# A change to a kernel

A Trainium2 kernel in raw Bass. Each change is traced through the code before it is run; then its result is given, and at the end why.

## The inputs

From the reference program:

~~~python
kernel_name = 'mk_perceiver_d1_seqx_r2_d4f21a'
~~~

The reference program's inputs, by name, type and shape:

~~~text
x: float32 [1, 512, 512]
ctx_768: float32 [1, 8192, 384]
L0_xattn_Wq: float32 [512, 512]
L0_xattn_bq: float32 [512]
L0_xattn_Wk: float32 [384, 512]
L0_xattn_bk: float32 [512]
L0_xattn_Wv: float32 [384, 512]
L0_xattn_bv: float32 [512]
L0_xattn_Wo: float32 [512, 512]
L0_xattn_bo: float32 [512]
L0_attn_Wq: float32 [512, 512]
L0_attn_Wk: float32 [512, 512]
L0_attn_Wv: float32 [512, 512]
L0_attn_Wo: float32 [512, 512]
L0_ffn_gate_w: float32 [512, 8]
L0_ffn_gate_b: float32 [8]
L0_ffn_w1: float32 [8, 512, 2048]
L0_ffn_b1: float32 [8, 2048]
L0_ffn_w2: float32 [8, 2048, 512]
L0_ffn_b2: float32 [8, 512]
~~~

## The kernel

This version passes the check below. Parts that the changes do not touch are left out, as marked.

~~~python
import numpy as np
import concourse.bass as bass
from concourse import mybir
from contextlib import ExitStack
F32 = mybir.dt.float32
F32R = mybir.dt.float32r
I32 = mybir.dt.int32
ALU = mybir.AluOpType
ACT = mybir.ActivationFunctionType
AX = mybir.AxisListType
P = 128
T, C, CK = 512, 512, 384
N = 8192
H, D = 16, 32
NT = T // P
NC = C // P
NK = CK // P
G, HG = NC, P // D
EPS = 1e-5
E, HID = 8, 2048
KB = 512
NB = N // KB
CB = KB // P
U = G * CB
RING = 8
WARM = 34
SP = 3
def bank(ps, i, n=512):
    return ps[:, i * 512:i * 512 + n]
def next_place(nc):
    return (nc.sbuf_base + 31) // 32 * 32
class Stage:
    pass
class LayerNorm:
    def __init__(self, s, ctx, name="ln"):
        nc = s.nc
        self.ps, self.eps, self.ident = s.ps, s.eps, s.ident
        self.stats, self.mv, self.std, self.rstd = \
            [ctx.enter_context(nc.sbuf_tensor(name + "_" + n, shape, F32))
             for n, shape in (("stats", [P, NT, 6]), ("mv", [P, NT, 2]), ("std", [P, NT]), ("rstd", [P, NT]))]
        (self.stats_done, self.mv_done, self.std_done, self.rstd_done, self.xn_done, self.turned, self.dve_kept,
         self.act_kept) = \
            [ctx.enter_context(nc.semaphore(name + "_" + n))
             for n in ("stats_done", "mv_done", "std_done", "rstd_done", "xn_done", "turned", "dve_kept", "act_kept")]
    def vector_moments(self, dve, before, src, tile=None):
        tiles = range(NT) if tile is None else (tile,)
        for t in tiles:
            dve.bn_stats(self.stats[:, t, :], src[:, t, :]).then_inc(self.stats_done, 1)
        for t in tiles:
            dve.wait_ge(self.stats_done, before * NT + t + 1)
            dve.bn_aggr(self.mv[:, t, :], self.stats[:, t, :]).then_inc(self.mv_done, 1)
# ... lines 52 to 60 stand in the diff
                              ALU.subtract, ALU.mult).then_inc(self.xn_done, 1)
    def tensor_turn(self, pe, before, src):
        for t in range(NT):
            pe.wait_ge(self.xn_done, before * NT + t + 1)
            for k in range(NC):
                last = pe.transpose(self.ps[:, k * 512 + t * P:k * 512 + t * P + P], src[:, t, k * P:k * P + P],
                                    self.ident[:, :])
                if t == NT - 1:
                    last.then_inc(self.turned, 1)
    def vector_keep(self, dve, before, dst):
        for k in range(0, NC, 2):
            dve.wait_ge(self.turned, before * NC + k + 1)
            dve.tensor_copy(dst[:, k, :], bank(self.ps, k)).then_inc(self.dve_kept, 1)
    def scalar_keep(self, act, before, dst):
        for k in range(1, NC, 2):
            act.wait_ge(self.turned, before * NC + k + 1)
            act.copy(dst[:, k, :], bank(self.ps, k)).then_inc(self.act_kept, 1)
    def wait_kept(self, eng, before):
        eng.wait_ge(self.dve_kept, (before + 1) * NC // 2)
        eng.wait_ge(self.act_kept, (before + 1) * NC // 2)
def cross_attention(s, d, wide, oacc, x1):
    nc, ps = s.nc, s.ps
    outer = ExitStack()
    with outer:
        def sb(ctx, name, shape, dt=F32):
            return ctx.enter_context(nc.sbuf_tensor(name, shape, dt))
        def sem(ctx, name):
            return ctx.enter_context(nc.semaphore(name))
        qs = wide[:, :, :].rearrange("p (j g) t -> p j g t", j=HG)
        qf = x1
        wk = [sb(outer, f"wk_{x}", [P, NK, C], F32R) for x in "hl"]
        wv = [sb(outer, f"wv_{x}", [P, NK, C], F32R) for x in "hl"]
        dacc_at = next_place(nc)
        dacc = sb(outer, "den_acc", [P, G, HG, T])
        ctxT = d["ctxT"].rearrange("(k p) n -> p k n", p=P)
        with ExitStack() as ctx:
            ks = sb(ctx, "k_stack", [P, 2, HG, KB], F32R)
            khl = sb(ctx, "k_split", [P, 2, KB], F32R)
            early = sb(ctx, "early", [P, 2])
            vb = sb(ctx, "v", [P, CB, G, P])
            ch = [sb(ctx, f"ctx_h{i}", [P, NK, KB], F32R) for i in range(2)]
            cl_at = next_place(nc)
            cl = [sb(ctx, f"ctx_l{i}", [P, NK, KB], F32R) for i in range(2)]
            pr_at = next_place(nc)
            pr = [sb(ctx, f"probs{i}", [P, HG, T]) for i in range(RING - 1)] + [x1]
            names = ("ctx_loaded", "ch_done", "cl_done", "v_made", "k_made", "v_kept", "kh_kept", "kl_kept",
                     "sa_ready", "sb_ready", "ea_done", "eb_done", "pv_done", "o_kept", "den_added")
            (ctx_loaded, ch_done, cl_done, v_made, k_made, v_kept, kh_kept, kl_kept,
             sa_ready, sb_ready, ea_done, eb_done, pv_done, o_kept, den_added) = \
                [sem(ctx, n) for n in names]
            k_stacked = [sem(ctx, f"k_stacked{g}") for g in range(G)]
            names = ("x_in", "ctx0_in", "wv_in", "wk_in", "wq_in_q_out", "small_in", "consts", "w_high", "w_low",
                     "q_done", "q_copied", "q_split", "q_stacked_pool", "q_stacked_first",
                     "q_stacked_second", "ident_in")
            (x_in, ctx0_in, wv_in, wk_in, wq_in_q_out, small_in, consts, w_high, w_low,
             q_done, q_copied, q_split, q_stacked_pool, q_stacked_first, q_stacked_second, ident_in) = \
# ... lines 117 to 120 left out
            x, xn = [at(n, [P, NT, C], s.wide_at + i * size) for i, n in enumerate(("x_in", "xn1"))]
# ... lines 122 to 131 left out
            with nc.Block() as block:
# ... lines 133 to 151 left out
                def stack_q(eng, g, n, done):
                    eng.wait_ge(q_split, g + n)
                    for j in range(HG):
                        for half in range(2):
                            src = (qh, ql)[half][g // 2][D * j:D * j + D, g % 2:g % 2 + n, :].bitcast(F32)
                            eng.dma_start(qs[64 * half:64 * half + 64, j, g:g + n, :].bitcast(F32)
                                          .rearrange("p g t -> p (g t)"),
                                          src.rearrange("p g t -> p (g t)").unsqueeze(1).broadcast_to([D, 2, n * T]))\
                               .then_inc(done, 16)
                @block.sync
                def _(sp):
                    def load(b, par):
                        sp.wait_ge(k_made, b * G - G)
                        src = ctxT[:, :, bass.ds(b * KB, KB)]
                        sp.dma_start(craw[par], src).then_inc(ctx_loaded, 16)
# ... lines 167 to 195 left out
                def _(pool):
                    pool.memset(s.eps[:, :], EPS).then_inc(consts, 1)
                    pool.memset(s.ones[:, :], 1.0).then_inc(consts, 1)
                    pool.wait_ge(s.ln.xn_done, NT)
# ... lines 200 to 219 left out
                def _(pe):
# ... lines 221 to 280 left out
                    s.ln.tensor_turn(pe, 0, xn)
                    pe.wait_ge(wq_in_q_out, 16)
                    s.ln.wait_kept(pe, 0)
# ... lines 284 to 337 left out
                def _(act):
# ... lines 339 to 346 left out
                    def keep_kh(b, g):
# ... lines 348 to 351 left out
                        act.activation(k_halves(m)[:, 0, :], bank(ps, 7), ACT.Identity,
                                       bias=s.bk[:, g:g + 1]).then_inc(kh_kept, 1)
# ... lines 354 to 365 left out
                    act.activation(early[:, 0:1], s.eps[:, :], ACT.Sqrt)
                    s.ln.scalar_roots(act, 0)
# ... lines 368 to 372 left out
                    s.ln.scalar_keep(act, 0, xnT)
                    act.wait_ge(wv_in, 16)
                    act.copy(wv[0][:, :, :], wv_raw).then_inc(w_high, 1)
                    act.activation(early[:, 1:2], s.eps[:, :], ACT.Exp)
# ... lines 377 to 418 left out
                def _(dve):
# ... lines 420 to 434 left out
                    s.ln.vector_moments(dve, 0, x)
                    s.ln.vector_normalise(dve, 0, x, xn)
# ... lines 437 to 439 left out
                    s.ln.vector_keep(dve, 0, xnT)
# ... lines 441 to 499 left out
def general_keys_values(s, d, kT_d, v_d, even):
    nc, ps = s.nc, s.ps
    with ExitStack() as ctx:
        def sb(name, shape, dt=F32):
            return ctx.enter_context(nc.sbuf_tensor(name, shape, dt))
# ... lines 505 to 512 left out
        with nc.Block() as block:
# ... lines 514 to 544 left out
            def _(act):
                with act.Fori(0, NB) as b:
                    act.wait_ge(stored, b * 32 + 32)
                    for g in range(G):
                        act.wait_ge(k_made, b * G + g + 1)
                        act.activation(kb[:, g, :], bank(ps, g), ACT.Identity, bias=s.bk[:, g:g + 1])\
# ... lines 551 to 558 left out
def general_heads(s, d, kT_d, v_d, even, oacc):
# ... lines 560 to 563 left out
    with ExitStack() as ctx:
        def sb(name, shape, dt=F32):
            return ctx.enter_context(nc.sbuf_tensor(name, shape, dt))
# ... lines 567 to 580 left out
        with nc.Block() as block:
# ... lines 582 to 632 left out
            def _(act):
                with act.Fori(0, H) as h:
                    with act.Fori(0, NT) as t:
                        r = h * NT + t
                        act.wait_ge(max_done, r + 1)
                        act.activation(sc[:, :], sc[:, :], ACT.Exp, bias=nmx[:, 0:1], accum_out=den[:, 0:1])\
                           .then_inc(e_done, 1)
            @block.vector
            def _(dve):
                dve.memset(flag[:, :], 1.0).then_inc(step, 1)
                with dve.Fori(0, H) as h:
                    with dve.Fori(0, NT) as t:
# ... lines 645 to 659 left out
                        then(6, dve.reciprocal(rden[:, :], den[:, :]))
# ... lines 661 to 683 left out
def sums(act, s, layer, g, junk, den, rden, junk_free):
    at = (layer * G + g) * 3
    for i, src in enumerate((den, rden)):
        if 2 * g + i:
            act.wait_ge(junk_free, 2 * g + i)
        act.activation(junk[:, :], src, ACT.Copy, accum_out=s.sums[:, at + i:at + i + 1]).then_inc(junk_free, 1)
# ... lines 690 to 693 left out
def test_and_output(s, d, oacc, dacc, x_out):
    nc, ps = s.nc, s.ps
    with ExitStack() as ctx:
        def sb(name, shape, dt=F32):
            return ctx.enter_context(nc.sbuf_tensor(name, shape, dt))
        def sem(name):
            return ctx.enter_context(nc.semaphore(name))
# ... lines 701 to 715 left out
        with nc.Block() as block:
# ... lines 717 to 757 left out
            def _(dve):
                for g in range(G):
                    dve.wait_ge(den_made, g + 1)
                    dve.reciprocal(rden[:, g, :], bank(ps, g)).then_inc(rec_done, 1)
                    dve.wait_ge(rec_done, g + 1)
                    divide(dve, s, 0, g, on[:, g, :], oacc[:, g, :], rden[:, g, :]).then_inc(div_done, 1)
                for t in range(NT):
# ... lines 765 to 768 left out
                    s.ln.vector_moments(dve, 1, x_out, t)
            @block.scalar
            def _(act):
                act.activation(junk[:, 0:1], s.eps[:, :], ACT.Sqrt).then_inc(root_ready, 1)
                act.wait_ge(root_ready, 1)
                for g in range(G):
                    act.wait_ge(div_done, g + 1)
                    act.activation(on[:, g, :], on[:, g, :], ACT.Identity, bias=s.bv[:, g:g + 1])\
# ... lines 777 to 781 left out
def cross_output(s, d, oacc, x_out):
    nc, ps = s.nc, s.ps
    with ExitStack() as ctx:
        def sb(name, shape, dt=F32):
            return ctx.enter_context(nc.sbuf_tensor(name, shape, dt))
# ... lines 787 to 792 left out
        with nc.Block() as block:
# ... lines 794 to 814 left out
            def _(act):
                for g in range(G):
                    act.activation(oacc[:, g, :], oacc[:, g, :], ACT.Identity, bias=s.bv[:, g:g + 1])\
# ... lines 818 to 823 left out
def self_attention(s, d, x, x_out, bad):
    nc, ps = s.nc, s.ps
    with ExitStack() as ctx:
        def sb(name, shape, dt=F32):
            return ctx.enter_context(nc.sbuf_tensor(name, shape, dt))
        def sem(name):
            return ctx.enter_context(nc.semaphore(name))
# ... lines 831 to 840 left out
        xn = sb("xn2", [P, NT, C])
# ... lines 842 to 866 left out
        def stack_q(eng, g):
            eng.wait_ge(ql_done, g + 2)
            for j in range(HG):
                for first, part, copies in ((32, qh, 2), (96, ql, 1)):
                    src = part[D * j:D * j + D, g:g + 2, :].bitcast(F32).rearrange("p g t -> p (g t)")
                    if copies > 1:
                        src = src.unsqueeze(1).broadcast_to([D, copies, 2 * T])
                    eng.dma_start(qs[first:first + D * copies, j, g:g + 2, :].bitcast(F32)
                                  .rearrange("p g t -> p (g t)"), src).then_inc(q_in[g // 2], 16)
# ... lines 876 to 884 left out
        with nc.Block() as block:
# ... lines 886 to 899 left out
            def _(pool):
# ... lines 901 to 904 left out
                pool.wait_ge(s.ln.xn_done, 2 * NT)
# ... lines 906 to 915 left out
            def _(pe):
                s.ln.tensor_turn(pe, 1, xn)
# ... lines 918 to 1000 left out
                        for m, (o, wo) in enumerate(((oTh, woh), (oTh, wol), (oTl, woh))):
                            last = pe.matmul(bank(ps, t), o[:, g, t * P:t * P + P], wo[:, g, :],
                                             start=(g == 0 and m == 0), stop=(g == G - 1 and m == 2))
                        if g == G - 1:
                            last.then_inc(y_made, 1)
                pe.wait_ge(min_done, 1)
                pe.matmul(ps[:, 4 * 512:4 * 512 + 1], s.ones[:, :], okm[:, :], start=True, stop=True)\
                  .then_inc(sum_made, 1)
            @block.vector
            def _(dve):
                s.ln.vector_normalise(dve, 1, x, xn)
                for k in range(NC):
                    dve.wait_ge(xh_kept, k + 1)
                    dve.tensor_tensor(xnT[1][:, k, :], bank(ps, k), xnT[0][:, k, :].bitcast(F32), ALU.subtract)\
                       .then_inc(xl_kept, 1)
                for g in range(G):
                    n = 2 * g + (NT if g >= 2 else 0)
                    dve.wait_ge(proj, n + 1)
                    dve.tensor_scalar(qf[:, g, :], bank(ps, 2 * g), float(D) ** -0.5, None, ALU.mult)\
                       .then_inc(q_step, 1)
                    dve.wait_ge(q_step, 2 * g + 1)
                    dve.tensor_copy(qh[:, g, :], qf[:, g, :]).then_inc(q_step, 1)
                    dve.wait_ge(q_step, 2 * g + 2)
                    dve.tensor_tensor(ql[:, g, :], qf[:, g, :], qh[:, g, :].bitcast(F32), ALU.subtract)\
                       .then_inc(ql_done, 1)
                    dve.wait_ge(k_step, g + 1)
                    dve.tensor_tensor(khl[:, 1, g, :], bank(ps, 2 * g + 1), khl[:, 0, g, :].bitcast(F32),
                                      ALU.subtract).then_inc(kl_done, 1)
                def finish(g):
                    dve.wait_ge(den_kept, g + 1)
                    if g >= 2:
                        dve.wait_ge(junk_free, g - 1)
                    dve.reciprocal(rden[g % 2][:, :], den[g % 2][:, :]).then_inc(r_done, 1)
                    dve.wait_ge(r_done, g + 1)
                    dve.wait_ge(o_made, g + 1)
                    divide(dve, s, 1, g, oT[:, g, :], bank(ps, 6), rden[g % 2][:, :]).then_inc(o_kept, 1)
                    dve.wait_ge(oh_kept, g + 1)
                    dve.tensor_tensor(oTl[:, g, :], oT[:, g, :], oTh[:, g, :].bitcast(F32), ALU.subtract)\
                       .then_inc(ol_kept, 1)
                dve.wait_ge(causal_in, 16)
                for g in range(G - 1):
                    finish(g)
                finish(G - 1)
                for t in range(NT):
                    dve.wait_ge(y_made, t + 1)
                    dve.tensor_tensor(x_out[:, t, :], x[:, t, :], bank(ps, t), ALU.add).then_inc(x_done, 1)
                    dve.wait_ge(x_done, t + 1)
                    s.ln.vector_moments(dve, 2, x_out, t)
                    if t == 0:
                        dve.wait_ge(junk_free, G)
                        dve.wait_ge(den_kept, G)
                        dve.wait_ge(o_kept, G)
                        dve.tensor_tensor(fine[:, :], s.sums[:, :], limit[:, 0, :], ALU.mult).then_inc(fine_done, 1)
                        dve.wait_ge(fine_done, 1)
                        dve.tensor_tensor(fine[:, :], fine[:, :], limit[:, 1, :], ALU.is_le).then_inc(fine_done, 1)
                        dve.wait_ge(fine_done, 2)
# ... lines 1057 to 1062 stand in the diff
                s.ln.scalar_roots(act, 1)
                act.copy(wh[0][:, :, :], w[0][:, :, :]).then_inc(wh_done, 1)
                act.copy(wh[1][:, :, :], w[1][:, :, :]).then_inc(wh_done, 1)
                for k in range(NC):
                    act.wait_ge(s.ln.turned, NC + k + 1)
                    act.copy(xnT[0][:, k, :], bank(ps, k)).then_inc(xh_kept, 1)
                act.copy(wh[2][:, :, :], w[2][:, :, :]).then_inc(wh_done, 1)
                act.activation(junk[:, 0:1], s.eps[:, :], ACT.Exp)
                for g in range(2):
                    act.wait_ge(proj, 2 * g + 2)
                    act.copy(khl[:, 0, g, :], bank(ps, 2 * g + 1)).then_inc(k_step, 1)
                for t in range(NT):
                    act.wait_ge(proj, 4 + t + 1)
                    act.copy(v[:, t, :], bank(ps, t)).then_inc(v_kept, 1)
                for g in range(2, G):
                    act.wait_ge(proj, NT + 2 * g + 2)
                    act.copy(khl[:, 0, g, :], bank(ps, 2 * g + 1)).then_inc(k_step, 1)
                def keep_den(g):
                    act.wait_ge(den_made, g + 1)
                    if g >= 2:
                        act.wait_ge(r_done, g - 1)
                    at = (G + g) * 3
                    act.activation(den[g % 2][:, :], bank(ps, 7), ACT.Copy,
                                   accum_out=s.sums[:, at:at + 1]).then_inc(den_kept, 1)
                def keep_oh(g):
                    act.wait_ge(o_kept, g + 1)
                    act.copy(oTh[:, g, :], oT[:, g, :]).then_inc(oh_kept, 1)
                def sum_reciprocal(g):
                    act.wait_ge(r_done, g + 1)
                    if g:
                        act.wait_ge(junk_free, g)
                    at = (G + g) * 3 + 1
                    act.activation(junk[:, :], rden[g % 2][:, :], ACT.Copy,
                                   accum_out=s.sums[:, at:at + 1]).then_inc(junk_free, 1)
                for h in range(H):
                    act.wait_ge(s_made, h + 1)
                    if h >= 2 * HG:
                        act.wait_ge(o_made, h // HG - 1)
                    act.activation(pr[h // HG % 2][:, h % HG, :], ps[:, 1536 * (h % 2):1536 * (h % 2) + TOT], ACT.Exp)\
                       .then_inc(e_done, 1)
                    if h == HG - 1:
                        act.copy(woh[:, :, :], w[3][:, :, :]).then_inc(wh_done, 1)
                    if h % HG == 2 and h > HG:
                        keep_den(h // HG - 1)
                    if h % HG == 1 and h > 2 * HG:
                        keep_oh(h // HG - 2)
                        sum_reciprocal(h // HG - 2)
                keep_den(G - 1)
# ... lines 1111 to 1116 stand in the diff
    nc, ps = s.nc, s.ps
    with ExitStack() as ctx:
        def sb(name, shape, dt=F32):
            return ctx.enter_context(nc.sbuf_tensor(name, shape, dt))
        def sem(name):
            return again(s, name)
        w = s.w
        ln = LayerNorm(s, ctx, "lng")
        w_again = sem("Gw_again")
        strip = sb("Gstrip", [P, T])
        qs = sb("Gq_stack_s", [P, HG, G, T], F32R)
        ks = sb("Gk_stack_s", [P, HG, G, T], F32R)
        v = sb("Gv_s", [P, NT, C])
        qh, ql = sb("Gqh_s", [P, G, T], F32R), sb("Gql_s", [P, G, T], F32R)
        khl = sb("Gkhl_s", [P, 2, G, T], F32R)
        early = ctx.enter_context(ExitStack())
        def eb(name, shape, dt=F32):
            return early.enter_context(nc.sbuf_tensor(name, shape, dt))
        xn_at = next_place(nc)
        xn = eb("Gxn2", [P, NT, C])
        qf = nc.alloc_sbuf_tensor_at("Gqf_s", [P, G, T], F32, offset=xn_at)
        xnT = [eb(f"GxnT2_{i}", [P, NC, T], F32R) for i in "hl"]
        wh = [eb(f"Gw{n}_high", [P, NC, C], F32R) for n in "qkv"]
        wl = [nc.alloc_sbuf_tensor_at(f"Gw{n}_low", [P, NC, C], F32R, offset=s.wide_at + 4 * i * NC * C)
              for i, n in enumerate("qkv")]
        wh_done, wl_done, xh_kept, xl_kept = [sem("G" + n) for n in ("wh_done_s", "wl_done_s", "xh_kept", "xl_kept")]
        strip_in = sem("Gstrip_in")
        first = [0, P, 512, 1024]
        width = [P * (t + 1) for t in range(NT)]
        kept = [sum(width[:t]) for t in range(NT)]
        tot = sum(width)
        tfirst = [0, 1024, 512, 512 + 256]
        twidth = [T - P * c for c in range(NT)]
        tkept = [sum(twidth[:c]) for c in range(NT)]
        proj = sem("Gs_proj")
        q_step, k_step, ql_done, kl_done = [sem("G" + n) for n in ("q_step", "k_step_s", "ql_done", "kl_done_s")]
        v_kept = sem("Gv_kept_s")
        q_in = [sem(f"Gq_in{g}") for g in range(G // 2)]
        k_in = [sem(f"Gk_in{g}") for g in range(G // 2)]
        bias_done, s_made, m_done, nm_done, e_done, r_done, n_done, np_done = \
            [sem("G" + n) for n in ("bias_done", "s_made", "m_done", "nm_done", "e_done", "r_done", "n_done", "np_done")]
        t_made, t_kept_a, t_kept_d, o_made, o_kept, y_made, x_done = \
            [sem("G" + n) for n in ("t_made", "t_kept_a", "t_kept_d", "o_made_s", "o_kept_s", "y_made_s", "x_done_s")]
        def stack_q(eng, g):
            eng.wait_ge(ql_done, g + 2)
            for j in range(HG):
                for half, part in enumerate((qh, ql)):
                    src = part[D * j:D * j + D, g:g + 2, :].bitcast(F32).rearrange("p g t -> p (g t)")
                    eng.dma_start(qs[64 * half:64 * half + 64, j, g:g + 2, :].bitcast(F32)
                                  .rearrange("p g t -> p (g t)"),
                                  src.unsqueeze(1).broadcast_to([D, 2, 2 * T])).then_inc(q_in[g // 2], 16)
        def stack_k(eng, g):
            eng.wait_ge(kl_done, g + 2)
            for j in range(HG):
                for half in range(2):
                    eng.dma_start(ks[64 * half:64 * half + 64, j, g:g + 2, :].bitcast(F32)
                                  .rearrange("p g t -> p (g t)"),
                                  khl[D * j:D * j + D, :, g:g + 2, :].bitcast(F32)
                                  .rearrange("p s g t -> p s (g t)")).then_inc(k_in[g // 2], 16)
        with nc.Block() as block:
            @block.tensor
            def _(pe):
                ln.tensor_turn(pe, 0, xn)
# ... lines 1180 to 1200 left out
            def _(dve):
                ln.vector_moments(dve, 0, x)
                ln.vector_normalise(dve, 0, x, xn)
# ... lines 1204 to 1220 left out
            def _(act):
                act.wait_ge(w_again, 64)
                act.copy(wh[0][:, :, :], w[0][:, :, :]).then_inc(wh_done, 1)
                ln.scalar_roots(act, 0)
                act.copy(wh[1][:, :, :], w[1][:, :, :]).then_inc(wh_done, 1)
                for k in range(NC):
                    act.wait_ge(ln.turned, k + 1)
# ... lines 1228 to 1250 left out
        SR = 4
        sc = [sb(f"Gscores{i}", [P, tot]) for i in range(SR)]
        pT = [nc.alloc_sbuf_tensor_at("GprobsT0", [P, HG, tot], F32, offset=s.wide_at), sb("GprobsT1", [P, HG, tot])]
        bias = [sb(f"Gbias{i}", [P, T]) for i in range(SR)]
# ... lines 1255 to 1259 left out
        with nc.Block() as block:
# ... lines 1261 to 1305 left out
                        scores(h + 2)
                    turn(h)
                    if h % HG == 0 and h:
                        weighted(h // HG - 1)
                weighted(G - 1)
                pe.wait_ge(o_kept, G)
                for t in range(NT):
                    for g in range(G):
                        last = pe.matmul(bank(ps, t), oT[:, g, t * P:t * P + P], w[3][:, g, :],
                                         start=(g == 0), stop=(g == G - 1))
                    last.then_inc(y_made, 1)
            @block.vector
            def _(dve):
                def finish(h):
                    dve.wait_ge(e_done, h * NT + NT)
                    dve.reciprocal(rden[:, h, :], den[:, h, :]).then_inc(r_done, 1)
                    dve.wait_ge(r_done, h + 1)
                    for t in (0, 1, 3):
                        p = sc[h % SR][:, kept[t]:kept[t] + width[t]]
                        dve.tensor_scalar(p, p, rden[:, h, t:t + 1], None, ALU.mult).then_inc(n_done, 1)
                def keep(h):
                    dve.wait_ge(t_made, h + 1)
                    if h >= 2 * HG and h % HG == 0:
                        dve.wait_ge(o_made, h // HG - 1)
                    g, j = h // HG, h % HG
                    dve.tensor_copy(pT[g % 2][:, j, 0:512], ps[:, 1536:2048]).then_inc(t_kept_d, 1)
                def keep_o(g):
                    dve.wait_ge(o_made, g + 1)
                    dve.tensor_copy(oT[:, g, :], bank(ps, 6 + g % 2)).then_inc(o_kept, 1)
                for h in range(H):
                    dve.wait_ge(bias_done, h + 1)
                    if h >= SR:
                        dve.wait_ge(t_made, h - SR + 1)
                    for t in range(NT):
                        dve.wait_ge(s_made, h * NT + max(t, 1) + 1)
                        dve.tensor_tensor_reduce(out=sc[h % SR][:, kept[t]:kept[t] + width[t]],
                                                 in0=ps[:, first[t]:first[t] + width[t]],
                                                 in1=bias[h % SR][:, T - width[t]:T], scale=1.0, scalar=NEG,
                                                 op0=ALU.add, op1=ALU.max, accum_out=mx[:, h, t:t + 1])\
                           .then_inc(m_done, 1)
                    dve.wait_ge(m_done, h * NT + NT)
                    dve.tensor_scalar(nmx[:, h, :], mx[:, h, :], -1.0, None, ALU.mult).then_inc(nm_done, 1)
                    if h:
                        finish(h - 1)
                    if h >= 2:
                        keep(h - 2)
                    if h % HG == 2 and h > HG:
                        keep_o(h // HG - 1)
                finish(H - 1)
                keep(H - 2)
                keep(H - 1)
                keep_o(G - 1)
                for t in range(NT):
                    dve.wait_ge(y_made, t + 1)
                    dve.tensor_tensor(x_out[:, t, :], x[:, t, :], bank(ps, t), ALU.add).then_inc(x_done, 1)
                    dve.wait_ge(x_done, t + 1)
# ... lines 1362 to 1367 stand in the diff
                    g, j = h // HG, h % HG
                    act.wait_ge(t_made, h + 1)
                    if h >= 2 * HG and h % HG == 0:
                        act.wait_ge(o_made, h // HG - 1)
                    act.copy(pT[g % 2][:, j, 512:512 + 384], ps[:, 1536 + 1024:1536 + 1024 + 384])\
                       .then_inc(t_kept_a, 1)
                    act.copy(pT[g % 2][:, j, 896:1280], ps[:, 1536 + 512:1536 + 512 + 384]).then_inc(t_kept_a, 1)
                for h in range(H):
                    act.wait_ge(nm_done, h + 1)
                    for t in range(NT):
                        p = sc[h % SR][:, kept[t]:kept[t] + width[t]]
                        act.activation(p, p, ACT.Exp, bias=nmx[:, h, t:t + 1],
                                       accum_out=den[:, h, t:t + 1]).then_inc(e_done, 1)
# ... lines 1381 to 1386 stand in the diff
                    pool.wait_ge(r_done, h + 1)
                    p = sc[h % SR][:, kept[2]:kept[2] + width[2]]
                    pool.tensor_scalar(p, p, rden[:, h, 2:3], None, ALU.mult).then_inc(np_done, 1)
                pool.wait_ge(strip_in, 16)
                for h in range(H):
                    if h >= SR:
                        pool.wait_ge(m_done, (h - SR + 1) * NT)
                    pool.tensor_scalar(bias[h % SR][:, :], strip[:, :], 2.0 ** (-8.0 / H * (h + 1)), None, ALU.mult)\
                        .then_inc(bias_done, 1)
                    if h >= 2:
                        scale(h - 2)
                scale(H - 2)
                scale(H - 1)
NEG = -3.0e38
def feed_forward(s, d, x, out):
    nc, ps = s.nc, s.ps
    HC = HID // 512
    TILES = T // P + E
    with ExitStack() as ctx:
        def sb(name, shape, dt=F32):
            return ctx.enter_context(nc.sbuf_tensor(name, shape, dt))
        def sem(name):
            return ctx.enter_context(nc.semaphore(name))
        table = sb("table", [1, TILES + 1], I32)
        read_at, write_at = sb("read_at", [P, TILES], I32), sb("write_at", [P, TILES], I32)
        weight = sb("slot_weight", [P, TILES])
        w1 = [nc.alloc_sbuf_tensor_at(f"w1_{i}", [P, NC, 512], F32, offset=s.wide_at + 4 * i * NC * 512)
              for i in range(HC)]
        w2 = [sb(f"w2_{i}", [P, 4, C]) for i in range(HC)]
        brow, pick = sb("bias_rows", [P, HID + C], F32R), sb("pick_rows", [P, P], F32R)
        table_done, slots_done, rows_out = [sem(n) for n in ("table_done", "slots_done", "rows_out")]
        xn_d, x_d = [nc.dram_tensor(n, (T, C), F32).ap() for n in ("xn_d", "x2_d")]
        b1_d, b2_d, bias_out = s.b1_d, s.b2_d, s.bias_out
        WC = 2 * HC
        w_in = [sem(f"w_in{i}") for i in range(WC)]
        raw = w1 + w2
        wh = [sb(f"wsplit_h{i}", [P, 4, 512], F32R) for i in range(HC)]
        wl = [sb(f"wsplit_l{i}", [P, 4, 512], F32R) for i in range(HC)]
        wh_done, wl_done, w2_used, h_made = [sem(n) for n in ("wh_done", "wl_done", "w2_used", "h_made")]
        def high(act, n, i, wait_free=True):
            act.wait_ge(w_in[i], n * 16 + 16)
            if wait_free:
                if i < HC:
                    act.wait_ge(w2_used, n * HC + i + 1)
                else:
                    act.wait_ge(h_made, n * HC + i - HC + 1)
            act.copy(wh[i % HC][:, :, :], raw[i][:, :, :]).then_inc(wh_done, 1)
        def low(dve, n, i):
            dve.wait_ge(wh_done, n * WC + i + 1)
            dve.tensor_tensor(wl[i % HC][:, :, :], raw[i][:, :, :], wh[i % HC][:, :, :].bitcast(F32),
                              ALU.subtract).then_inc(wl_done, 1)
        xg = [sb(f"xg_{i}", [P, NC, P], F32R) for i in "hl"]
        xg_made, xgh_kept, xgl_kept = [sem(n) for n in ("xg_made", "xgh_kept", "xgl_kept")]
        def keep(dve, it):
            turned = bank(ps, 6).rearrange("p (k n) -> p k n", n=P)
            dve.wait_ge(xg_made, it + 1)
# ... lines 1443 to 1455 left out
        with ExitStack() as rc:
            def rb(name, shape, dt=F32):
                return rc.enter_context(nc.sbuf_tensor(name, shape, dt))
            xn = rb("xn3", [P, NT, C])
# ... lines 1460 to 1466 left out
            gw, gb, tri, iota8, iotaT = s.gw, s.gb, s.tri, s.iota8, s.iotaT
            A = [rb(f"route{i}", [P, NT, E]) for i in range(12)]
            (lg, ex, sco, e1, c1, o1, s2, c2, oh, pre, rk, tmp) = A
            S = [rb(f"tok{i}", [P, NT]) for i in range(11)]
            (m, sm, rs, m1, i1, m2, i2, v1, v2, es, wt) = S
            sums = rb("sums", [P, E])
            cum = [rb(f"cum{i}", [P, 2 * E]) for i in range(4)]
            nt4 = rb("nt4", [P, E, 4])
            cmp = rb("cmp", [P, TILES, E])
            tabf = rb("tabf", [P, TILES + 1])
            step, lg_made, shifted, exped, rank_made, oh_ready, put_done, slots_made, cleared, chosen_done = \
                [rc.enter_context(nc.semaphore(n)) for n in ("r_step", "lg_made", "shifted", "exped", "rank_made",
                                                             "oh_ready", "put_done", "slots_made", "r_cleared",
                                                             "chosen_done")]
            def row(t):
                return t[:, :].unsqueeze(2).broadcast_to([P, NT, E])
            i8 = iota8[:, :].unsqueeze(1).broadcast_to([P, NT, E])
            with nc.Block() as block:
                @block.sync
                def _(sp):
                    for i in range(HC):
                        sp.dma_start(raw[i][:, :, :], d["w12"][E - 1, i, :, :, :]).then_inc(w_in[i], 16)
                    sp.dma_start(x_d.rearrange("(t p) c -> p t c", p=P), x[:, :, :]).then_inc(rows_out, 16)
                    sp.wait_ge(s.ln.xn_done, 3 * NT)
                    sp.dma_start(xn_d.rearrange("(t p) c -> p t c", p=P), xn[:, :, :]).then_inc(rows_out, 16)
                    for i in range(HC, WC):
                        sp.dma_start(raw[i][:, :, :], d["w12"][E - 1, i, :, :, :]).then_inc(w_in[i], 16)
                    sp.wait_ge(rows_out, 32)
                @block.tensor
                def _(pe):
                    s.ln.tensor_turn(pe, 2, xn)
                    pe.wait_ge(s.routing_in, 128)
                    s.ln.wait_kept(pe, 1)
                    for t in range(NT):
                        for k in range(NC):
                            last = pe.matmul(ps[:, t * E:t * E + E], xnT[:, k, t * P:t * P + P], gw[:, k, :],
                                             start=(k == 0), stop=(k == NC - 1))
                    last.then_inc(lg_made, 1)
                    stay_awake(pe, 5)
                    pe.wait_ge(oh_ready, 1)
                    pe.matmul(ps[:, 512:512 + NT * E], s.ones[:, :], pre[:, :, :], start=True, stop=False)
                    pe.matmul(ps[:, 512:512 + NT * E], tri[:, :], oh[:, :, :], start=False, stop=True)
                    pe.matmul(ps[:, 1024:1024 + E], s.ones[:, :], sums[:, :], start=True,
                              stop=True).then_inc(rank_made, 1)
                    stay_awake(pe, 5)
                    pe.wait_ge(chosen_done, NT)
                    for k in range(NC):
                        for t in range(NT):
                            last = pe.matmul(ps[:, 6 * 512 + k * P:6 * 512 + k * P + P], xn[:, t, k * P:k * P + P],
                                             chosen[:, t, :], start=(t == 0), stop=(t == NT - 1))
                    last.then_inc(xg_made, 1)
                    for t in range(NT):
                        pe.wait_ge(put_done, t + 1)
                        last = pe.matmul(ps[:, 1536:1536 + 2 * TILES], put[:, t, :],
                                         what[:, t, :, :].rearrange("p a b -> p (a b)"),
                                         start=(t == 0), stop=(t == NT - 1))
# ... lines 1523 to 1529 stand in the diff
                    act.wait_ge(shifted, 1)
                    act.activation(ex[:, :, :], tmp[:, :, :], ACT.Exp).then_inc(exped, 1)
                    for i in range(2, HC):
                        high(act, 0, i, False)
                @block.gpsimd
                def _(pool):
                    pool.memset(brow[:, :].bitcast(F32), 0.0)
                    pool.memset(pick[:, :].bitcast(F32), 0.0).then_inc(cleared, 1)
                    pool.wait_ge(cleared, 1)
                    pool.memset(pick[0:2, :].bitcast(F32), 1.0)
                    pool.wait_ge(bias_out, 64)
                    load_biases(pool, b1_d[:, E - 1, :], b2_d[:, E - 1, :])
                @block.vector
                def _(dve):
                    n = [0]
                    def then(ins):
                        n[0] += 1
                        ins.then_inc(step, 1)
# ... lines 1548 to 1554 stand in the diff
                    dve.wait_ge(lg_made, 1)
                    psl = ps[:, 0:NT * E].rearrange("p (t e) -> p t e", e=E)
                    then(dve.tensor_tensor(lg[:, :, :], psl, gb[:, :].unsqueeze(1).broadcast_to([P, NT, E]), ALU.add))
                    then(dve.tensor_reduce(m[:, :], lg[:, :, :], AX.X, ALU.max))
                    dve.tensor_tensor(tmp[:, :, :], lg[:, :, :], row(m), ALU.subtract).then_inc(shifted, 1)
                    dve.wait_ge(exped, 1)
                    then(dve.tensor_reduce(sm[:, :], ex[:, :, :], AX.X, ALU.add))
                    then(dve.reciprocal(rs[:, :], sm[:, :]))
                    then(dve.tensor_tensor(sco[:, :, :], ex[:, :, :], row(rs), ALU.mult))
                    def top(src, val, idx, eq, cand):
                        then(dve.tensor_reduce(val[:, :], src[:, :, :], AX.X, ALU.max))
                        then(dve.tensor_tensor(eq[:, :, :], src[:, :, :], row(val), ALU.is_equal))
                        then(dve.scalar_tensor_tensor(cand[:, :, :], eq[:, :, :], -float(E), i8, ALU.mult, ALU.add))
                        then(dve.tensor_reduce(idx[:, :], cand[:, :, :], AX.X, ALU.min))
                        then(dve.tensor_scalar(idx[:, :], idx[:, :], float(E), None, ALU.add))
                    top(sco, m1, i1, e1, c1)
                    then(dve.tensor_tensor(o1[:, :, :], i8, row(i1), ALU.is_equal))
                    then(dve.scalar_tensor_tensor(s2[:, :, :], o1[:, :, :], -2.0, sco[:, :, :], ALU.mult, ALU.add))
                    top(s2, m2, i2, e1, c2)
                    for val, idx, v in ((m1, i1, v1), (m2, i2, v2)):
                        then(dve.tensor_scalar(v[:, :], val[:, :], 0.0, None, ALU.is_gt))
                        then(dve.scalar_tensor_tensor(v[:, :], idx[:, :], 1.0, v[:, :], ALU.add, ALU.mult))
                    then(dve.tensor_tensor(es[:, :], v1[:, :], v2[:, :], ALU.max))
                    then(dve.tensor_scalar(es[:, :], es[:, :], -1.0, None, ALU.add))
                    then(dve.tensor_tensor(oh[:, :, :], i8, row(es), ALU.is_equal))
                    then(dve.memset(pre[:, 0, :], 0.0))
                    for t in range(1, NT):
                        then(dve.tensor_tensor(pre[:, t, :], pre[:, t - 1, :], oh[:, t - 1, :], ALU.add))
                    dve.tensor_tensor(sums[:, :], pre[:, NT - 1, :], oh[:, NT - 1, :], ALU.add).then_inc(oh_ready, 1)
                    then(dve.tensor_tensor(tmp[:, :, :], sco[:, :, :], oh[:, :, :], ALU.mult))
                    then(dve.tensor_reduce(wt[:, :], tmp[:, :, :], AX.X, ALU.add))
                    dve.wait_ge(rank_made, 1)
                    for j in range(4):
                        then(dve.tensor_scalar(nt4[:, :, j], ps[:, 1024:1024 + E], float(P * j), None, ALU.is_gt))
                    then(dve.memset(nt4[:, E - 1, 0:1], 1.0))
                    then(dve.tensor_reduce(cum[0][:, 0:E], nt4[:, :, :], AX.X, ALU.add))
                    for i in range(3):
                        then(dve.tensor_tensor(cum[i + 1][:, 0:E], cum[i][:, 0:E],
                                               cum[i][:, 2 ** i:E + 2 ** i], ALU.add))
                    incl = cum[3][:, 0:E].unsqueeze(1).broadcast_to([P, TILES, E])
                    then(dve.tensor_tensor(cmp[:, :, :], incl, iotaT[:, :].unsqueeze(2).broadcast_to([P, TILES, E]),
                                           ALU.is_gt))
                    then(dve.tensor_reduce(tabf[:, 0:TILES], cmp[:, :, :], AX.X, ALU.add))
                    then(dve.tensor_scalar(tabf[:, 0:TILES], tabf[:, 0:TILES], -1.0, 0.0, ALU.add, ALU.max))
                    then(dve.tensor_scalar(tabf[:, TILES:TILES + 1], cum[3][:, 0:1], 2.0, None, ALU.max))
                    dve.tensor_copy(table[:, :], tabf[0:1, :]).then_inc(table_done, 1)
                    base = cum[3][:, 1:E + 1].unsqueeze(1).broadcast_to([P, NT, E])
                    then(dve.tensor_scalar(rk[:, :, :], ps[:, 512:512 + NT * E].rearrange("p (t e) -> p t e", e=E),
                                           1.0, None, ALU.add))
                    then(dve.scalar_tensor_tensor(tmp[:, :, :], base, float(P), rk[:, :, :], ALU.mult, ALU.add))
                    then(dve.tensor_tensor(tmp[:, :, :], tmp[:, :, :], oh[:, :, :], ALU.mult))
                    then(dve.tensor_reduce(pos[:, :], tmp[:, :, :], AX.X, ALU.add))
                    then(dve.tensor_scalar(pos[:, :], pos[:, :], -1.0, None, ALU.add))
                    mk = marks[:, :].unsqueeze(1).broadcast_to([P, NT, TILES + 1])
                    then(dve.tensor_tensor(past[:, :, :], mk, pos[:, :].unsqueeze(2).broadcast_to([P, NT, TILES + 1]),
                                           ALU.is_le))
# ... lines 1611 to 1632 left out
        with ExitStack() as ec:
# ... lines 1634 to 1650 left out
            with nc.Block() as block:
# ... lines 1652 to 1670 left out
                def _(pool):
# ... lines 1672 to 1677 left out
                    def step(i):
                        pool.tensor_tensor(spare[:, i:i + 1], s.eps[:, :], s.eps[:, :], ALU.add)
# ... lines 1680 to 1809 left out
def layer(nc, d, out):
    s = Stage()
    s.nc = nc
    with ExitStack() as ctx:
        def sb(name, shape, dt=F32):
            return ctx.enter_context(nc.sbuf_tensor(name, shape, dt))
# ... lines 1816 to 1819 left out
        s.eps = sb("eps", [P, 1])
        s.ones = sb("ones", [P, P])
        s.ln = LayerNorm(s, ctx)
# ... lines 1823 to 1898 left out
~~~

## The check

Each version is built for the chip and then run in the instruction-level simulator with its race detector on. The run must end, and the outputs must be finite and agree with the reference within bounds. A version can fail by a data race, a semaphore race, a deadlock, NaN or inf, wrong values, a read of memory that it has not written, or a refusal by the build. The simulator fills memory that was never written with NaN and refuses most reads of bytes that still belong to an earlier tile. The race detector takes semaphore waits and drains, with what follows from them, as order. Queue order serves between TensorE's matmuls and transposes, except in the row-tile case below; on another engine it does not order a compute instruction's write after an earlier compute instruction's read, whatever the distance. It also counts as data races, when nothing orders them, two engines on one PSUM bank and 32-partition quadrant, reads included; two matmuls from different row tiles of one tiling mode into one bank and quadrant; and two Pool instructions in which different Q7 cores both read or both write the same 16 partitions, the cores being counted from each operand's start partition. A wait on an engine's compute instruction covers its earlier compute instructions. Most reads of SBUF or PSUM bytes last written under another tensor's name are refused, padding included.

## Change 1, to the kernel above

~~~diff
--- before.py
+++ after.py
@@ -52,9 +52,13 @@
     def scalar_roots(self, act, before):
         act.wait_ge(self.mv_done, before * NT + NT)
         act.activation(self.std[:, :], self.mv[:, :, 1], ACT.Sqrt, bias=self.eps[:, 0:1]).then_inc(self.std_done, 1)
-    def vector_normalise(self, dve, before, src, dst):
+    def vector_inverse(self, dve, before):
         dve.wait_ge(self.std_done, before + 1)
         dve.reciprocal(self.rstd[:, :], self.std[:, :]).then_inc(self.rstd_done, 1)
+    def vector_normalise(self, dve, before, src, dst):
+        self.vector_inverse(dve, before)
+        self.vector_scale(dve, before, src, dst)
+    def vector_scale(self, dve, before, src, dst):
         dve.wait_ge(self.rstd_done, before + 1)
         for t in range(NT):
             dve.tensor_scalar(dst[:, t, :], src[:, t, :], self.mv[:, t, 0:1], self.rstd[:, t:t + 1],
@@ -1057,6 +1061,7 @@
                         dve.tensor_reduce(okm[:, :], fine[:, :], AX.X, ALU.min).then_inc(min_done, 1)
                 dve.wait_ge(sum_made, 1)
                 dve.tensor_scalar(bad[:, :], ps[:, 4 * 512:4 * 512 + 1], float(P), None, ALU.is_lt)
+                s.ln.vector_inverse(dve, 2)
             @block.scalar
             def _(act):
                 act.wait_ge(s.w_loaded, 64)
@@ -1111,6 +1116,7 @@
                 keep_oh(G - 2)
                 sum_reciprocal(G - 2)
                 act.activation(s.ln.std[:, 0:1], s.eps[:, :], ACT.Sqrt)
+                s.ln.scalar_roots(act, 2)
                 keep_oh(G - 1)
                 sum_reciprocal(G - 1)
 def general_self(s, d, x, x_out):
@@ -1362,6 +1368,8 @@
                     ln.vector_moments(dve, 1, x_out, t)
                 dve.wait_ge(ln.mv_done, 2 * NT)
                 dve.tensor_copy(s.ln.mv[:, :, :], ln.mv[:, :, :])
+                dve.wait_ge(ln.std_done, 2)
+                dve.reciprocal(s.ln.rstd[:, :], s.ln.std[:, :])
             @block.scalar
             def _(act):
                 def keep(h):
@@ -1381,6 +1389,8 @@
                     if h:
                         keep(h - 1)
                 keep(H - 1)
+                act.wait_ge(ln.mv_done, 2 * NT)
+                act.activation(s.ln.std[:, :], ln.mv[:, :, 1], ACT.Sqrt, bias=s.eps[:, 0:1]).then_inc(ln.std_done, 1)
             @block.gpsimd
             def _(pool):
                 def scale(h):
@@ -1523,7 +1533,6 @@
                     last.then_inc(slots_made, 1)
                 @block.scalar
                 def _(act):
-                    s.ln.scalar_roots(act, 2)
                     s.ln.scalar_keep(act, 2, xnT)
                     for i in range(2):
                         high(act, 0, i, False)
@@ -1548,7 +1557,7 @@
                         dve.wait_ge(step, n[0])
                     for c in cum:
                         dve.memset(c[:, :], 0.0)
-                    s.ln.vector_normalise(dve, 2, x, xn)
+                    s.ln.vector_scale(dve, 2, x, xn)
                     s.ln.vector_keep(dve, 2, xnT)
                     for i in range(2):
                         low(dve, 0, i)
~~~

### Trace

1. The diff, hunk by hunk.
 - `LayerNorm`: `vector_normalise` is split into `vector_inverse` (wait `std_done`, reciprocal into `rstd`, inc `rstd_done`) and `vector_scale` (wait `rstd_done`, four `tensor_scalar` writes).
 - `self_attention`, vector queue: `s.ln.vector_inverse(dve, 2)` is appended after the write of `bad`.
 - `self_attention`, scalar queue: `s.ln.scalar_roots(act, 2)` goes between the one-column `Sqrt` on `s.ln.std[:, 0:1]` and `keep_oh(G - 1)`.
 - `general_self`, vector: a wait `ln.std_done >= 2` and a reciprocal from `s.ln.std` into `s.ln.rstd`.
 - `general_self`, scalar: a wait `ln.mv_done >= 2 * NT` and a `Sqrt` from `ln.mv` into `s.ln.std`, inc `ln.std_done`.
 - `feed_forward`, scalar: `scalar_roots(act, 2)` is removed.
 - `feed_forward`, vector: `vector_normalise(2)` becomes `vector_scale(2)`.

2. The split itself. For `before` = 0 and 1, `vector_normalise` calls `vector_inverse` and then `vector_scale`. The instruction sequence is the old one: wait `std_done >= before + 1`, reciprocal with inc `rstd_done`, wait `rstd_done >= before + 1`, four scalings. Those callers emit unchanged code.

3. The appended `vector_inverse(dve, 2)`. It waits `std_done >= 3`. The increments of `std_done` come one per `scalar_roots` call: `before` = 0 in `cross_attention`, 1 in `self_attention` at the head of the scalar queue, and now 2 later in that same queue. The value 3 can be reached if the third call runs. `rstd` was last read by the scalings of `vector_normalise(dve, 1, ...)`, far earlier on the vector queue. Those scalings increment `xn_done`, and the tensor engine's turn, scalar keep and later stages follow from it, so the vector queue's later waits cover those reads.

4. The inserted `scalar_roots(act, 2)` and its wait. The first line is `act.wait_ge(self.mv_done, before * NT + NT)`. With `before` = 2 and `NT` = 4 the target is 12. Who raises `mv_done`? Each `bn_aggr` in `vector_moments` adds 1. The `before` = 0 call handles four tiles and reaches 4. `test_and_output` calls `s.ln.vector_moments(dve, 1, x_out, t)` for four tiles and reaches 8. The last four come from `s.ln.vector_moments(dve, 2, x_out, t)` in the vector queue of `self_attention`. `vector_moments` itself counts on this, since it waits `stats_done >= before * NT + t + 1`, which is 9 to 12 for `before` = 2. So the scalar queue stops at this wait until all four moments of the `self_attention` output are finished.

5. What the vector queue must pass to produce those moments. In order it runs `for g in range(G - 1): finish(g)`, then `finish(G - 1)`, then the `for t in range(NT)` loop that holds `vector_moments(dve, 2, ...)`. With `G` = `NC` = 4, the calls are `finish(0)`, `finish(1)`, `finish(2)` and `finish(3)`. Inside `finish(g)` stands `dve.wait_ge(oh_kept, g + 1)` before the subtraction that forms `oTl`. For g = 3 that target is 4.

6. Who raises `oh_kept`? Only `keep_oh(g)` in the scalar queue: `act.copy(oTh[:, g, :], oT[:, g, :]).then_inc(oh_kept, 1)`. Run the head loop with `H` = 16 and `HG` = 4. The condition `h % HG == 1 and h > 2 * HG` holds at h = 9, giving `keep_oh(0)`, and at h = 13, giving `keep_oh(1)`. After the loop come `keep_den(3)`, `keep_oh(2)` and `sum_reciprocal(2)`, and `oh_kept` stands at 3. The fourth increment belongs to `keep_oh(G - 1)`, which the diff shows below the inserted line.

7. Question: can the vector queue get past `finish(3)` with `oh_kept` at 3? No: the wait needs 4 and precedes every `vector_moments(dve, 2, ...)` on that queue. Question: can the scalar queue reach `keep_oh(3)` without the moments? The Trainium skill's PSUM page says ScalarE and VectorE queues are strict FIFO, and the wait of `scalar_roots` is issued ahead of `keep_oh(3)`. The `Sqrt` cannot be bypassed. The cycle is: scalar waits for `mv_done` = 12, vector waits for `oh_kept` = 4, and each increment lies behind the other's wait.

8. Could `mv_done` reach 12 early by another route? `general_self` makes its own `LayerNorm(s, ctx, "lng")`, whose `mv_done` is a separate semaphore, and `feed_forward` adds no moments in the printed lines. The residual add in the vector loop also needs `y_made`; the output projection multiplies `oTl` of every g, so the tensor engine is likewise stuck behind `finish(3)`. No printed line breaks the cycle.

9. The one-column write before it. `act.activation(s.ln.std[:, 0:1], s.eps[:, :], ACT.Sqrt)` was already there as a table preload. It now sits just in front of a second write that covers the same column, both on the scalar queue. Between the two issues stands the `mv_done` wait, whose vector side would have waited on `oh_kept`; this pair matters only if the queue gets beyond that wait, which it does not.

10. `general_self`. `ln.scalar_roots(act, 0)` takes the local `std_done` to 1, and the added `Sqrt` takes it to 2, which the vector wait `ln.std_done >= 2` expects. `ln.mv_done` reaches 8 from two calls of four. The vector queue's moments there need `y_made` and `o_kept`, and the scalar `keep(H - 1)` precedes the added wait, so this copy of the idea orders its last keep ahead of the wait. The operands are fp32 SBUF views of `[P, NT]`, and of `[P, 1]` for the bias.

11. `feed_forward`. Removing `scalar_roots(2)` also drops its wait on `mv_done`. `vector_scale(2)` waits `rstd_done >= 3`, which the appended `vector_inverse(2)` would supply. Those counts agree, yet this block is reached only after `self_attention` ends.

12. Weighing. The counts in the split, in `general_self` and in `feed_forward` are consistent. The placement in `self_attention` is not: the `mv_done >= 12` wait stands ahead of `keep_oh(3)`, on which the moments depend through `finish(3)`. This cycle holds on every schedule and comes before any possible race on `std`. The forecast is a deadlock in `self_attention`.

Verdict before the run: it deadlocks (chance of passing: 2 in 100).

### Result

The version deadlocked.

~~~text
DeadlockException: Deadlock detected!
simulate(): machine quiescent with 39 timeline(s) still parked — deadlock:
  core 0 I-4441: parked on SemWait { wait: SyncWait { sync_type: semaphore, id: 161, ant_name: Some("ol_kept"), wait_mode: sem_ge_imm, wait_value: Some(4), wait_reg: None }, receive_overhead_ns: 29 }
  core 0 I-4534: parked on SemWait { wait: SyncWait { sync_type: semaphore, id: 160, ant_name: Some("oh_kept"), wait_mode: sem_ge_imm, wait_value: Some(4), wait_reg: None }, receive_overhead_ns: 7 }
~~~

## Trying a fix

Steps 4 to 7 found it: `oh_kept` at 4 (I-4534) is the wait in `finish(3)`; `ol_kept` at 4 (I-4441) waits behind it. The two lines shown omit `mv_done`. The roots must follow `sum_reciprocal(G - 1)`, since later moments also stand behind `junk_free` at 4.

~~~diff
--- before.py
+++ after.py
@@ -1117,7 +1117,7 @@
                 sum_reciprocal(G - 2)
                 act.activation(s.ln.std[:, 0:1], s.eps[:, :], ACT.Sqrt)
-                s.ln.scalar_roots(act, 2)
                 keep_oh(G - 1)
                 sum_reciprocal(G - 1)
+                s.ln.scalar_roots(act, 2)
 def general_self(s, d, x, x_out):
     nc, ps = s.nc, s.ps
~~~

Both increments that the vector queue needs now precede the `mv_done` wait, so all four moments can finish and `vector_inverse(dve, 2)` gets its third `std_done`. The one-column `Sqrt` is ordered before the full write of `std` through `oh_kept` and `mv_done`. The counts for `rstd_done` agree at 3, and no memory is added. What remains is a race in left-out lines or in `general_self`, which the deadlock hid; that seems unlikely. Chance of passing: 90 in 100.

The patched version passed the check.

The run confirms that the moved line ends the deadlock, and the check found no second fault behind it; the patched version was not run on a chip. The patch cures the fault and keeps every hunk, giving up only a place ahead of the last keep that could never work. That I-4441 waits behind `finish(3)` is likely, since no wait on `ol_kept` is printed. The hunks in `general_self` and `feed_forward` were not tested alone.

## Why change 1 failed

A semaphore wait must not stand ahead of an increment on which its own target depends, when both are on one in-order queue. The dependence is in the printed code; the queue order is from the PSUM page of the Trainium skill. Before the change, `scalar_roots(act, 2)` stood in the block of `feed_forward`, after `self_attention` had issued all its keeps and moments. A chip would hang as well, since the waits are real and the queues are in order.

The trace in hindsight. The forecast was right. Steps 4 to 7 decided it. Step 8 rests partly on left-out lines where it speaks of the tensor engine. Step 10 is wrong that `ln.mv_done` reaches 8 from two calls of four: one call handles four tiles and four later calls handle one tile each, though the total of 8 is right. Steps 10 and 11 relied on unprinted queue parts, but the patched version keeps those hunks and passes, though no run tested them alone. The doubt in step 9, two writes of `std` column 0 on one queue, is settled for the check too: the patched version keeps both, and the vector queue's wait on the last keep, followed by the `mv_done` wait, orders them.

To carry over. When an instruction with a wait is moved into an earlier in-order queue, trace what raises its semaphore back to the start, and check that no increment on that path stands later on the same queue.
